# A change to a kernel

A Trainium2 kernel in raw Bass. Each change is traced through the code before it is run; then its result is given, and at the end why.

## The inputs

From the reference program:

~~~python
kernel_name = 'mk_gnn_preln_d2_gnn_r8_2e2e8d'
~~~

The reference program's inputs, by name, type and shape:

~~~text
x: float32 [6250, 160]
src: int32 [200000]
dst: int32 [200000]
edge_attr_3: float32 [200000, 3]
edge_attr_4: float32 [200000, 4]
edge_attr_64: float32 [200000, 64]
node_vec1: float32 [6250, 1]
L0_gnn_W_skip0: float32 [64, 96]
L0_gnn_W_skip1: float32 [32, 32]
L0_gnn_W_nl0: float32 [64, 64]
L0_gnn_W_nl1: float32 [32, 32]
L0_gnn_W_fc1: float32 [64, 64]
L0_gnn_W_fc2: float32 [64, 224]
L0_gnn_W_out_s: float32 [96, 96]
L0_gnn_W_out_v: float32 [128, 32]
L1_gnn_lin1_ws: float32 [64, 64]
L1_gnn_lin1_wv: float32 [32, 32]
L1_gnn_fc_w1: float32 [64, 64]
L1_gnn_fc_w2: float32 [64, 224]
L1_gnn_sc_ws: float32 [64, 96]
L1_gnn_sc_wv: float32 [32, 32]
L1_gnn_lin2_ws: float32 [96, 96]
L1_gnn_lin2_wv: float32 [128, 32]
~~~

## The kernel

This version passes the check below. Parts that the changes do not touch are left out, as marked.

~~~python
import numpy as np
import concourse.bass as bass
from concourse import mybir
from contextlib import ExitStack
FP32 = mybir.dt.float32
INT32 = mybir.dt.int32
ALU = mybir.AluOpType
ACT = mybir.ActivationFunctionType
AX = mybir.AxisListType
P = 125
NODES = 6250
EDGES = 200000
S_CH, V_CH = 64, 32
CH = S_CH + 3 * V_CH
NT = NODES // P
NB = 5
STEPS = NT // NB
G = 8
GROUPS = EDGES // (P * G)
HID = 64
WCOLS = 224
MSG = 96 + 3 * 128
OUT = 96 + 3 * V_CH
FEATS = 352
ROW = 256
SUMS = 2 * 97
X_ROUNDS = ((4, 5), (6, 7), (0, 1), (2, 3))
NEAR = 64
ACCS = 4
ACC_ROWS = NODES + 2 * P
LANES = 128
WINDOW = 128
ZERO_PARTS = 6
ZERO_COLS = ACC_ROWS * OUT // 128 // ZERO_PARTS
PAST_COLS = (ACC_ROWS - NODES) * OUT // 128
MAPS = CH + OUT
MAPS_A = MAPS - 2 * V_CH
BANK = 512
W_SS, W_VV, W_SV, W_DOT, W_CROSS = 0, 64, 96, 160, 192
def bc(ap, axis, n):
    ap = ap.unsqueeze(axis)
    shape = list(ap.shape)
    shape[axis] = n
    return ap.to_broadcast(shape)
def due(n, least=1):
    return not isinstance(n, int) or n >= least
def loop(engine, first, end, body, peel=1):
    for i in range(first, first + peel):
        body(i)
    with engine.Fori(first + peel, end) as i:
        body(i)
def exists(i):
    return not isinstance(i, int) or i >= 0
class Phase:
    pass
def allocate(nc, ctx):
    k = Phase()
    def sb(name, shape, dt=FP32):
        return ctx.enter_context(nc.sbuf_tensor(name, shape, dt))
    k.zero = sb("zero", [128, ZERO_COLS])
    k.zeroed = [ctx.enter_context(nc.semaphore(f"zeroed{l}")) for l in (0, 1)]
# ... lines 62 to 67 left out
    k.iota_row = sb("iota_row", [128, WINDOW])
# ... lines 69 to 82 left out
    k.banks = [ctx.enter_context(nc.psum_tensor(f"bank{n}", [128, BANK], FP32)) for n in range(8)]
    k.table = [nc.dram_tensor(f"table{l}", [NODES, CH], FP32).ap() for l in (0, 1)]
    k.x1 = nc.dram_tensor("x1", [P, NT * CH], FP32).ap()
    k.spans = nc.dram_tensor("spans", [GROUPS // 2, 8], FP32).ap()
    k.rhat = nc.dram_tensor("rhat", [P, GROUPS * G * 3], FP32).ap()
    k.acc = [[nc.dram_tensor(f"acc{l}_{n}", [ACC_ROWS, OUT], FP32).ap() for n in range(ACCS)]
             for l in (0, 1)]
    return k
def zero_part(engine, k, layer, n, m):
    view = k.acc[layer][n].rearrange("r c -> (r c)").rearrange("(p f) -> p f", p=128)
    engine.dma_start(view[:, m * ZERO_COLS:(m + 1) * ZERO_COLS], k.zero[:, :]).then_inc(k.zeroed[layer], 16)
def zero_past_nodes(engine, k, layer):
    rows = k.acc[layer][0][NODES:ACC_ROWS, :].rearrange("r c -> (r c)").rearrange("(p f) -> p f", p=128)
    engine.dma_start(rows, k.zero[:, 0:PAST_COLS]).then_inc(k.zeroed[layer], 16)
ZEROINGS = (ACCS - 1) * ZERO_PARTS + 1
def setup_phase(nc, k, w, ea3, attr, dst_col):
    ctx = ExitStack()
    with ctx:
        def sb(name, shape, dt=FP32):
            return ctx.enter_context(nc.sbuf_tensor(name, shape, dt))
        def sem(name):
            return ctx.enter_context(nc.semaphore(name))
        CHUNKS = 4
        EC = GROUPS * G // CHUNKS
# ... lines 107 to 111 left out
        PART = GROUPS // 2
# ... lines 113 to 136 left out
            sem("last"))
# ... lines 138 to 201 left out
        def _(act):
            for c in range(CHUNKS):
                act.wait_ge(s_sum, c + 1)
                if c:
                    act.wait_ge(s_unit, c)
                nc.scalar.activation(nrm[:, :], ss[:, :], ACT.Sqrt).then_inc(s_norm, 1)
        @block.tensor
        def _(pe):
            pe.wait_ge(s_mask, 5)
            pe.wait_ge(s_ends_p, 8)
            for c in range(8):
                nc.tensor.transpose(k.banks[c][0:PART, 0:P], ends_p[:, c, :], k.ident[0:P, 0:P]).then_inc(s_ends_ps, 1)
        @block.vector
        def _(dve):
# ... lines 216 to 251 left out
            def parts(x):
                return x.rearrange("p (e g) -> p e g", e=4)
            def near_parts(x):
                return x.rearrange("p (e g h) -> p e g h", e=4, h=2)
# ... lines 256 to 282 left out
            nc.vector.scalar_tensor_tensor(fits[:, :], widest[:, :], float(WINDOW), near_fits[:, :], ALU.is_lt,
                                           ALU.mult).then_inc(s_last, 1)
            dve.wait_ge(s_last, 6)
            nc.vector.scalar_tensor_tensor(k.narrow[:, :], least_step[:, :], 0.0, fits[:, :], ALU.is_ge, ALU.mult)
# ... lines 287 to 307 left out
def node_phase(nc, k, phase, x_in, x_out):
    combine, project = phase > 0, phase < 2
    ctx = ExitStack()
    with ctx:
        def sb(name, shape, dt=FP32):
            return ctx.enter_context(nc.sbuf_tensor(f"nodes{phase}_{name}", shape, dt))
        def sem(name):
            return ctx.enter_context(nc.semaphore(f"n{phase}_{name}"))
# ... lines 316 to 339 left out
        last = phase - 1
# ... lines 341 to 344 left out
        def upto(n, name):
            return n * len(order) + (order.index(name) + 1)
        PRE = "scaled" if phase == 2 else "pre"
        IN_USED = "x1" if combine else "cent"
        block = ctx.enter_context(nc.Block())
        def choose(engine, program):
            if phase < 2:
                program(ACCS if combine else 0)
                return
            narrow = engine.value_load(k.narrow[0:1, 0:1], min_val=0, max_val=1)
            with engine.If(narrow):
                program(2)
            with engine.Else():
                program(ACCS)
        @block.sync
        def _(sp):
            def program(copies):
                def load(n, b):
                    sp.dma_start(x[b][:, :, :].rearrange("p t c -> p (t c)"),
                                 x_in[:, bass.ds(n * (NB * CH), NB * CH)]).then_inc(in_dma[b], 16)
                    for a in range(copies):
                        sums = k.acc[last][a][0:NODES, :].rearrange("(p t) c -> p (t c)", p=P)
                        sp.dma_start(acc[b][:, a, :, :].rearrange("p t c -> p (t c)"),
                                     sums[:, bass.ds(n * (NB * OUT), NB * OUT)]).then_inc(in_dma[b], 16)
# ... lines 369 to 376 left out
        def _(dve):
            def program(copies):
                def both(i):
                    for b in (0, 1):
# ... lines 381 to 383 left out
                        if combine:
                            A, pre = acc[b], acc[b][:, 0, :, :]
                            if copies == 4:
                                nc.vector.tensor_tensor(A[:, 0:2, :, :].rearrange("p a t c -> p (a t c)"),
                                                        A[:, 0:2, :, :].rearrange("p a t c -> p (a t c)"),
                                                        A[:, 2:4, :, :].rearrange("p a t c -> p (a t c)"),
                                                        ALU.add).then_inc(dve_done, 1)
                                dve.wait_ge(dve_done, upto(n, "pairs"))
                            nc.vector.tensor_tensor(pre, pre, A[:, 1, :, :], ALU.add
                                                    ).then_inc(dve_done, 1 if copies == 4 else 2)
                            dve.wait_ge(dve_done, upto(n, "pre"))
                            if phase == 2:
                                nc.vector.tensor_tensor(
                                    pre, pre, bc(k.attr_c[:, bass.ds(n * NB, NB)], 2, OUT),
                                    ALU.mult).then_inc(dve_done, 1)
                            dve.wait_ge(gated, n + 1)
                            nc.vector.tensor_tensor(y[:, :, 0:S_CH], pre[:, :, 0:S_CH], gate[:, :, 0:S_CH],
                                                    ALU.mult).then_inc(dve_done, 1)
                            for c in range(3):
                                lo = S_CH + V_CH * c
                                ins = nc.vector.tensor_tensor(
                                    y[:, :, lo:lo + V_CH], pre[:, :, 96 + V_CH * c:96 + V_CH * (c + 1)],
                                    gate[:, :, S_CH:96], ALU.mult)
                            ins.then_inc(dve_done, 1)
                            dve.wait_ge(dve_done, upto(n, "vectors"))
                            if due(n):
                                dve.wait_ge(x1_stored, n * 16)
                            nc.vector.tensor_tensor(x1[:, :, :], x[b][:, :, :], y[:, :, :],
                                                    ALU.add).then_inc(dve_done, 1)
                            dve.wait_ge(dve_done, upto(n, "x1"))
                        if project:
                            nc.vector.tensor_reduce(sum_x[:, :], src[:, :, :], AX.X, ALU.add).then_inc(dve_done, 1)
                            dve.wait_ge(dve_done, upto(n, "sum_x"))
                            nc.vector.tensor_scalar(mean[:, :], sum_x[:, :], 1.0 / CH, None,
                                                    ALU.mult).then_inc(dve_done, 1)
                            dve.wait_ge(dve_done, upto(n, "mean"))
                            nc.vector.tensor_tensor(cent[:, :, :], src[:, :, :], bc(mean[:, :], 2, CH),
                                                    ALU.subtract).then_inc(dve_done, 1)
                            dve.wait_ge(dve_done, upto(n, "cent"))
                            nc.vector.tensor_tensor(square[:, :, :], cent[:, :, :], cent[:, :, :],
                                                    ALU.mult).then_inc(dve_done, 1)
                            dve.wait_ge(dve_done, upto(n, "square"))
                            nc.vector.tensor_reduce(sum_sq[:, :], square[:, :, :], AX.X, ALU.add).then_inc(dve_done, 1)
                            dve.wait_ge(dve_done, upto(n, "sum_sq"))
                            nc.vector.tensor_scalar(var[:, :], sum_sq[:, :], 1.0 / CH, 1e-5, ALU.mult,
                                                    ALU.add).then_inc(dve_done, 1)
                            dve.wait_ge(std_ready, n + 1)
                            nc.vector.reciprocal(rstd[:, :], std[:, :]).then_inc(dve_done, 1)
# ... lines 432 to 434 left out
                            nc.vector.scalar_tensor_tensor(h[:, :, :], cent[:, :, :], 0.0, bc(rstd[:, :], 2, CH),
                                                           ALU.max, ALU.mult).then_inc(dve_done, 1)
                loop(dve, 0, STEPS // 2, both)
            choose(dve, program)
        @block.scalar
        def _(act):
            def transposed_out(n):
                act.wait_ge(transposed, n + 1)
                for to, of, rows in ((hT_a, 0, 128), (hT_b, 2, V_CH)):
                    nc.scalar.activation(
                        to[:, 0:4, :].rearrange("r t p -> r (t p)"),
                        k.banks[of][0:rows, 0:4 * P], ACT.Copy).then_inc(hT_ready, 1)
                nc.scalar.activation(hT_a[:, 4, :], k.banks[1][:, 0:P], ACT.Copy).then_inc(hT_ready, 1)
                nc.scalar.activation(hT_b[:, 4, :], k.banks[1][0:V_CH, P:2 * P],
                                     ACT.Copy).then_inc(hT_ready, 1)
            def maps_out(n):
# ... lines 451 to 472 left out
                rows = k.table[phase].rearrange("(p t) c -> p t c", p=P)
                act.dma_start(rows[:, bass.ds(n * NB, NB), :], maps[:, :, 0:CH]).then_inc(table_stored, 16)
                rows = k.acc[phase][0][0:NODES, :].rearrange("(p t) c -> p t c", p=P)
                act.dma_start(rows[:, bass.ds(n * NB, NB), :], maps[:, :, CH:MAPS]).then_inc(skip_stored, 16)
            def both(i):
                for b in (0, 1):
# ... lines 479 to 503 left out
        if project:
            @block.tensor
            def _(pe):
                def step(n):
# ... lines 508 to 510 left out
                    for t in range(NB):
# ... lines 512 to 514 left out
                        ins = nc.tensor.transpose(k.banks[bank][0:V_CH, col:col + P], h[:, t, 128:CH],
                                                  k.ident[0:P, 0:P])
                    ins.then_inc(transposed, 1)
                    pe.wait_ge(hT_ready, (n + 1) * 4)
                    if due(n):
# ... lines 520 to 526 left out
def edge_phase(nc, k, layer, ef, idx, idx_rows, keycol, keys, vec, e0=None):
    ctx = ExitStack()
    with ctx:
        def sb(name, shape, dt=FP32):
            return ctx.enter_context(nc.sbuf_tensor(f"e{layer}_{name}", shape, dt))
        def two(name, shape, dt=FP32):
            return [sb(f"{name}{b}", shape, dt) for b in (0, 1)]
        def sem(name):
            return ctx.enter_context(nc.semaphore(f"e{layer}_{name}"))
        def sems(name, n=2):
            return [sem(f"{name}{m}") for m in range(n)]
# ... lines 538 to 541 left out
        vec_in = two("vec", [P, G, 3])
        hid = two("hid", [128, 4 * P])
        wts = two("wts", [P, G, WCOLS])
        xg = two("xg", [LANES, G, CH])
        msg = two("msg", [P, G, MSG])
        same_in = two("same", [P, G, WINDOW])
# ... lines 548 to 551 left out
        qs = two("q", [P, G, S_CH])
        y = sb("y", [P, G, 3, V_CH])
        d = sb("d", [P, G, 3, V_CH])
        dd = sb("dd", [P, G, V_CH])
        cross = sb("cross", [P, G, 6, V_CH])
# ... lines 557 to 575 left out
        relative = sb("relative", [P, G])
# ... lines 577 to 583 left out
        messages = sems("messages")
        w_psum, w_ready = sems("w_psum"), sems("w_ready")
        slotted, finished, keys_used = sem("slotted"), sem("finished"), sem("keys_used")
        turned_psum, turned_ready = sem("turned_psum"), sem("turned_ready")
# ... lines 588 to 599 left out
        q_ready, spread = slotted, finished
        if layer == 1:
            e0_in = sem("e0_in")
        level, side_level = sem("level"), sem("side_level")
        LAST = GROUPS // 2 - 1
        block = ctx.enter_context(nc.Block())
        def choose(engine, program):
            narrow = engine.value_load(k.narrow[0:1, 0:1], min_val=0, max_val=1)
            with engine.If(narrow):
                program(layer == 0, layer == 1)
            with engine.Else():
                program(False, False)
        def nth(i, b, q):
            return i * 4 + (2 * b + q // 2)
        def pair(i, b, q):
            return i * 8 + (4 * b + q)
        def rounds(i, b, r):
            return (i * 2 + b) * len(X_ROUNDS) + r
        def before(i, b):
            return (i, 0) if b else (i - 1, 1)
        @block.sync
        def _(sp):
            def program(x_window, windowed):
                def load_early(i, b):
                    g = i * 2 + b
                    if not x_window:
                        if due(i):
                            sp.wait_ge(gathered[b], i * (16 * G))
                        sp.dma_start(idx_in[b][0:P, :], idx[:, bass.ds(g * G, G)]).then_inc(indexed[b], 16)
                    if due(i):
                        sp.wait_ge(hid_psum[b], i)
                    sp.dma_start(ef_in[b][:, :], ef[bass.ds(g * 128, 128), :]).then_inc(features[b], 16)
                def load_vectors(i, b):
                    g = i * 2 + b
                    if windowed:
                        if due(i):
                            sp.wait_ge(messages[b], i)
                        sp.dma_start(key_in[b][:, :], keycol[:, bass.ds(g * G, G)]).then_inc(keyed[b], 16)
                        if due(i):
                            sp.wait_ge(spread, i * 2 + (b - 1))
                    else:
                        first = isinstance(i, int) and (i, b) == (1, 0)
                        if due(i):
                            sp.wait_ge(keys_used, 1 if first else i * 2 + (b - 2))
                    sp.dma_start(vec_in[b][:, :, :].rearrange("p g a -> p (g a)"),
                                 vec[:, bass.ds(g * (G * 3), G * 3)]).then_inc(loaded[b], 16)
                def load_keys(i, b):
                    g, b = i * 2 + (b - 1), 1 - b
                    col = keycol[:, bass.ds(g * G, G)]
                    row = keys[bass.ds(g, 1), :].to_broadcast([LANES, G * P])
                    if due(g, 2):
                        sp.wait_ge(keys_used, g - 1)
                    sp.dma_start(keyrow[b][:, :, :].rearrange("p g e -> p (g e)"), row).then_inc(keyed[b], 16)
                    sp.dma_start(key_in[b][:, :], col).then_inc(keyed[b], 16)
                def load_rows(i, b):
                    if due(i):
                        sp.wait_ge(hot_ready, i * 2 + (b - 1))
                    for h in (0, 1):
                        lo = h * (G // 2 * P)
                        sp.dma_start(row_of[b][h * NEAR:(h + 1) * NEAR, :],
                                     idx_rows[bass.ds(i * 2 + b, 1), lo:lo + G // 2 * P]
                                     .to_broadcast([NEAR, G // 2 * P])).then_inc(rows_in[b], 16)
                def load_window(i, b):
                    if due(i):
                        sp.wait_ge(x_psum, (i * 2 + (b - 1)) * len(X_ROUNDS))
                        sp.sem_inc(went_on, 1)
                    for h in (0, 1):
                        first = sp.value_load(k.near_i[0:1, bass.ds(i * 2 + b, 1), h:h + 1]
                                              .rearrange("p g h -> p (g h)"), min_val=0, max_val=NODES - NEAR)
                        sp.dma_start(xw[b][h * NEAR:(h + 1) * NEAR, :],
                                     k.table[layer][bass.ds(first, NEAR), :]).then_inc(window_in[b], 16)
                def store_window(i, b):
                    sp.wait_ge(sums_ready, i * 2 + (b + 1))
                    sp.sem_inc(went_on, 1)
                    if b:
                        sp.wait_ge(win_added[0], (i + 1) * 16)
                    elif due(i):
                        sp.wait_ge(win_added[1], i * 16)
                    sp.sem_inc(went_on, 1)
                    first = sp.value_load(k.base_i[0:1, bass.ds(i * 2 + b, 1)], min_val=0, max_val=NODES - 1)
                    sp.dma_start(k.acc[layer][1][bass.ds(first, WINDOW), :],
                                 win_outs[b][:, :]).then_inc(win_added[b], 16)
# ... lines 682 to 719 left out
                if layer == 0:
                    sp.wait_ge(k.zeroed[1], 16 * (ZERO_PARTS + 1 if x_window else ZEROINGS))
            choose(sp, program)
        @block.gpsimd
        def _(pool):
            def program(x_window, windowed):
                def gather(i, b, j):
                    pool.indirect_dma_start(xg[b][:, j, :], None, k.table[layer],
                                            bass.IndirectOffsetOnAxis(ap=idx_in[b][:, j:j + 1], axis=0)
                                            ).then_inc(gathered[b], 16)
                def before_gathers(i, b):
                    pool.wait_ge(indexed[b], (i + 1) * 16)
                    if due(i):
                        pool.wait_ge(messages[b], i)
                    pool.sem_inc(passed, 1)
                def scatter(i, b, j):
                    if isinstance(i, int) and i + b + j == 0:
                        if layer == 0:
                            pool.wait_ge(k.zeroed[0], 16 * ZEROINGS)
                        pool.wait_ge(lanes_set, 1)
                    if j == 0:
                        pool.wait_ge(slotted, i * 2 + (b + 1))
                    if j >= ACCS:
                        pool.wait_ge(added[b][j - ACCS], (i + 1) * 16)
                    elif b:
                        pool.wait_ge(added[0][j + G - ACCS], (i + 1) * 16)
                    else:
                        if due(i):
                            pool.wait_ge(added[1][j + G - ACCS], i * 16)
                    pool.sem_inc(passed, 1)
                    pool.indirect_dma_start(k.acc[layer][j % ACCS],
                                            bass.IndirectOffsetOnAxis(ap=slot[b][:, j:j + 1], axis=0),
                                            outs[b][:, j, :], None, compute_op=ALU.add).then_inc(added[b][j], 16)
                def gathers_alone(i):
                    for b in (0, 1):
                        before_gathers(i, b)
                        for j in range(G):
                            gather(i, b, j)
                def scatters_alone(i):
                    for b in (0, 1):
                        for j in range(G):
                            scatter(i, b, j)
                def both(i):
                    for b in (0, 1):
                        before_gathers(i, b)
                        for j in range(G):
                            gather(i, b, j)
                            if exists(i - 2):
                                scatter(i - 2, b, j)
# ... lines 769 to 777 left out
                for b in (0, 1):
                    for j in range(G):
                        pool.wait_ge(added[b][j], (LAST + 1) * 16)
            choose(pool, program)
        @block.tensor
        def _(pe):
            def program(x_window, windowed):
                def fc1_of(i, b):
                    pe.wait_ge(features[b], (i + 1) * 16)
                    if due(i) or b:
                        pe.wait_ge(hid_ready[1 - b], i + b)
                    nc.tensor.matmul(hid_ps[:, 0:4 * P], fc1[:, :], ef_in[b][:, :], start=True,
                                     stop=True).then_inc(hid_psum[b], 1)
                def weights_of(i, b, q, j, t):
                    half, cols = 64 * (t // 4), (t % 4) * P
                    return nc.tensor.matmul(w_ps[q % 2][0:P, j * WCOLS:(j + 1) * WCOLS],
                                            hid[b][half:half + 64, cols:cols + P], fc2[half:half + 64, :],
                                            start=True, stop=True)
                def x_of(b, m, t):
                    half, cols = NEAR * (t // 4), (t % 4) * P
                    return nc.tensor.matmul(x_ps[0:P, m * CH:(m + 1) * CH],
                                            hot[b][half:half + NEAR, cols:cols + P],
                                            xw[b][half:half + NEAR, :], start=True, stop=True)
                def weights(i, b, q):
                    if q % 2:
                        return
                    if q == 0:
                        pe.wait_ge(hid_ready[b], i + 1)
                    if due(i) or b or q:
                        pe.wait_ge(w_ready[0], nth(i, b, q))
                        pe.wait_ge(w_ready[1], nth(i, b, q))
                    for j in (0, 1):
                        lower = weights_of(i, b, 0, j, q + j)
                        upper = weights_of(i, b, 1, j, G // 2 + q + j)
                    lower.then_inc(w_psum[0], 1)
                    upper.then_inc(w_psum[1], 1)
# ... lines 814 to 816 left out
                        pe.wait_ge(window_in[b], (i + 1) * 32)
                        pe.wait_ge(hot_ready, i * 2 + (b + 1))
                    if due(i) or b or q > 1:
                        pe.wait_ge(w_ready[q % 2], nth(i, b, q))
                    if due(i) or b or q:
                        pe.wait_ge(x_ready, rounds(i, b, q))
                    for j, t in enumerate(X_ROUNDS[q]):
                        w = weights_of(i, b, q, j, 2 * q + j)
                        x = x_of(b, j, t)
                    w.then_inc(w_psum[q % 2], 1)
                    x.then_inc(x_psum, 1)
                def turn(i, b, q):
                    if q == 0:
                        pe.wait_ge(messages[b], i + 1)
                    if due(i) or b or q:
                        pe.wait_ge(turned_ready, pair(i, b, q) * 2)
                    for j in (0, 1):
                        for c, (lo, size) in enumerate(((0, 96), (96, 128), (224, 128))):
                            ins = nc.tensor.transpose(turned_ps[j][0:size, c * P:(c + 1) * P],
                                                      msg[b][:, 2 * q + j, lo:lo + size], k.ident[0:P, 0:P])
                        ins.then_inc(turned_psum, 1)
                def map_pair(i, b, q):
                    pe.wait_ge(turned_ready, pair(i, b, q) * 2 + 2)
                    if due(i) or b or q:
                        pe.wait_ge(mapped_ready, pair(i, b, q))
                    for j in (0, 1):
                        to = mapped_ps[0:P, j * ROW:(j + 1) * ROW]
                        nc.tensor.matmul(to[:, 0:96], turned[j][0:96, 0, :], out_s[:, :], start=True, stop=True)
                        nc.tensor.matmul(to[:, 96:160], turned[j][:, 1, :], k.map_q[layer][:, :],
                                         start=True, stop=True)
                        ins = nc.tensor.matmul(to[:, 160:224], turned[j][:, 2, :], k.map_yz[layer][:, :],
                                               start=True, stop=True)
                    ins.then_inc(mapped_psum, 1)
                def sum_pair(i, b, q):
                    if q == 0:
                        pe.wait_ge(finished, i * 2 + (b + 1))
                    if due(i) or b or q:
                        pe.wait_ge(sums_ready, pair(i, b, q))
                    for j in (0, 1):
                        row = mapped[b][:, 2 * q + j, :].rearrange("p (h c) -> p h c", h=2)[:, :, 0:97]
                        ins = nc.tensor.matmul(sums_ps[0:P, j * SUMS:(j + 1) * SUMS], same[b][:, 2 * q + j, :],
                                               row, start=True, stop=True)
                    ins.then_inc(sums_psum, 1)
                def agg_window(i, b, j):
                    if j == 0:
                        pe.wait_ge(messages[b], i + 1)
                        pe.wait_ge(spread, i * 2 + (b + 1))
                        if due(i):
                            pe.wait_ge(win_agg[b], i)
                    ins = nc.tensor.matmul(agg_ps[b][:, 0:MSG], same_in[b][:, j, :], msg[b][:, j, :],
                                           start=j == 0, stop=j == G - 1)
                    if j == G - 1:
                        ins.then_inc(summed[b], 1)
                def transposes(i, b):
                    pe.wait_ge(win_agg[b], i + 1)
                    if due(i) or b:
                        pe.wait_ge(turned_ready, i * 2 + b)
                    for c in range(4):
                        lo = 0 if c == 0 else 96 + 128 * (c - 1)
                        ins = nc.tensor.transpose(win_T_ps[:, c * WINDOW:(c + 1) * WINDOW],
                                                  agg_sb[b][:, lo:lo + 128], k.ident[:, :])
                    ins.then_inc(turned_psum, 1)
                def map_window(i, b):
                    pe.wait_ge(turned_ready, i * 2 + (b + 1))
# ... lines 881 to 889 left out
                    for c in range(3):
                        lo = 96 + V_CH * c
                        ins = nc.tensor.matmul(win_out_ps[:, lo:lo + V_CH], winT[b][:, 1 + c, :], out_v[:, :],
                                               start=False, stop=c == 2)
                    ins.then_inc(sums_psum, 1)
                def windows(i, b, next_weights):
                    last = before(i, b)
                    for j in range(G):
                        agg_window(i, b, j)
                        if j % 2:
                            next_weights(j // 2)
                        if j == 2 and exists(last[0]):
                            transposes(*last)
                        if j == 5 and exists(last[0]):
                            map_window(*last)
# ... lines 905 to 918 left out
                def ahead(i, b, q):
                    if x_window:
                        weights_and_x(i, b, q)
                    else:
                        weights(i, b, q)
# ... lines 924 to 927 left out
                def slot(i, b, ahead_too=True):
                    def next_hidden():
                        if ahead_too:
                            fc1_of(i + 1, b)
                    def next_weights(q):
                        if ahead_too:
                            ahead(i + 1, b, q)
                    if windowed:
                        next_hidden()
                        windows(i, b, next_weights)
                    else:
                        pairs(i, b, next_hidden, next_weights)
                def both(i):
                    for b in (0, 1):
                        slot(i, b)
# ... lines 943 to 954 left out
        def _(act):
            def program(x_window, windowed):
                def hidden(i, b):
                    act.wait_ge(hid_psum[b], i + 1)
                    if layer == 0:
                        nc.scalar.activation(hid[b][:, :], hid_ps[:, 0:4 * P], ACT.Relu).then_inc(hid_ready[b], 1)
                    else:
                        nc.scalar.activation(hid[b][:, :], hid_ps[:, 0:4 * P], ACT.Silu,
                                             scale=HID ** -0.5).then_inc(hid_ready[b], 1)
                def weights(i, b, q):
                    if q == 0:
                        if due(i):
                            act.wait_ge(messages[b], i)
                    act.wait_ge(w_psum[q % 2], nth(i, b, q) + 1)
                    first = 2 * q if x_window else G // 2 * (q % 2) + 2 * (q // 2)
                    to = wts[b][:, first:first + 2, :]
                    of = w_ps[q % 2][0:P, 0:2 * WCOLS].rearrange("p (j w) -> p j w", j=2)
                    if layer == 1:
                        for j in (0, 1):
                            nc.scalar.activation(to[:, j, 0:W_SV], of[:, j, 0:W_SV], ACT.Copy,
                                                 scale=e0_all[:, bass.ds((i * 2 + b) * G + (first + j), 1)])
                        to, of = to[:, :, W_SV:WCOLS], of[:, :, W_SV:WCOLS]
                    nc.scalar.activation(to, of, ACT.Copy).then_inc(w_ready[q % 2], 1)
                def spread_q(i, b, tiles):
                    if 0 in tiles:
                        act.wait_ge(q_ready, i * 2 + (b + 1))
                    for j in tiles:
                        for c in range(3):
                            lo = 96 + 128 * c
                            ins = nc.scalar.activation(msg[b][:, j, lo:lo + S_CH], qs[b][:, j, :], ACT.Copy,
                                                       scale=vec_in[b][:, j, c:c + 1])
                    if G - 1 in tiles:
                        ins.then_inc(spread, 1)
                def x_out(i, b, r):
                    tiles = X_ROUNDS[r]
                    act.wait_ge(x_psum, rounds(i, b, r) + 1)
                    nc.scalar.activation(xg[b][0:P, tiles[0]:tiles[-1] + 1, :].rearrange("p j c -> p (j c)"),
                                         x_ps[0:P, 0:len(tiles) * CH], ACT.Copy).then_inc(x_ready, 1)
                def turned_out(i, b, q):
                    if due(i) or b or q:
                        act.wait_ge(mapped_psum, pair(i, b, q))
                    for j in (0, 1):
                        act.wait_ge(turned_psum, pair(i, b, q) * 2 + (j + 1))
                        nc.scalar.activation(turned[j][0:96, 0, :], turned_ps[j][0:96, 0:P], ACT.Copy)
                        nc.scalar.activation(turned[j][:, 1:3, :].rearrange("c m e -> c (m e)"),
                                             turned_ps[j][:, P:3 * P], ACT.Copy).then_inc(turned_ready, 1)
                def mapped_out(i, b, q):
                    if due(i):
                        act.wait_ge(sums_psum, pair(i - 1, b, q) + 1)
                    act.wait_ge(mapped_psum, pair(i, b, q) + 1)
                    nc.scalar.activation(
                        mapped[b][:, 2 * q:2 * q + 2, 0:224],
                        mapped_ps[0:P, :].rearrange("p (j c) -> p j c", j=2)[:, :, 0:224],
                        ACT.Copy).then_inc(mapped_ready, 1)
                def sums_out(i, b, q):
                    if due(i):
                        act.wait_ge(added[b][2 * q], i * 16)
                    if due(i):
                        act.wait_ge(added[b][2 * q + 1], i * 16)
                    act.wait_ge(sums_psum, pair(i, b, q) + 1)
                    sums = sums_ps[0:P, 0:2 * SUMS].rearrange("p (j h c) -> p j h c", j=2, h=2)
                    nc.scalar.activation(mass[b][:, 2 * q:2 * q + 2], sums[:, :, 1, 96], ACT.Copy)
                    nc.scalar.activation(outs[b][0:P, 2 * q:2 * q + 2, :].rearrange("p j (h c) -> p j h c", h=2),
                                         sums[:, :, :, 0:96], ACT.Copy).then_inc(sums_ready, 1)
                def window_steps(i, b):
                    def window_out():
                        act.wait_ge(summed[b], i + 1)
                        nc.scalar.activation(agg_sb[b][:, :], agg_ps[b][:, 0:MSG], ACT.Copy).then_inc(win_agg[b], 1)
                    def transposed_out():
                        act.wait_ge(turned_psum, i * 2 + (b + 1))
                        nc.scalar.activation(winT[b][:, :, :].rearrange("c m e -> c (m e)"), win_T_ps[:, :],
                                             ACT.Copy).then_inc(turned_ready, 1)
                    def rows_out():
                        act.wait_ge(sums_psum, i * 2 + (b + 1))
                        if due(i):
                            act.wait_ge(win_added[b], i * 16)
                        nc.scalar.activation(win_outs[b][:, :], win_out_ps[:, 0:OUT],
                                             ACT.Copy).then_inc(sums_ready, 1)
                    return window_out, transposed_out, rows_out
                def windows(i, b, next_weights, next_spread=True):
                    last = before(i, b)
                    after = (i + 1, 0) if b else (i, 1)
                    moves = window_steps(*last) if exists(last[0]) else ()
                    for q in range(4):
                        if q in (0, 1, 3) and moves:
                            moves[(0, 1, None, 2)[q]]()
                        next_weights(q)
                        if q < 3 and next_spread:
                            spread_q(*after, range(G)[3 * q:3 * q + 3])
# ... lines 1044 to 1057 left out
                def ahead(i, b, q):
                    weights(i, b, q)
                    if x_window:
                        x_out(i, b, q)
# ... lines 1062 to 1069 left out
                def slot(i, b, ahead_too=True):
                    def next_hidden():
                        if ahead_too:
                            hidden(i + 1, b)
                    def next_weights(q):
                        if ahead_too:
                            ahead(i + 1, b, q)
                    if windowed:
                        next_hidden()
                        windows(i, b, next_weights, next_spread=ahead_too or b == 0)
                    else:
                        pairs(i, b, next_hidden, next_weights)
                def both(i):
                    for b in (0, 1):
                        slot(i, b)
# ... lines 1085 to 1096 left out
        def _(dve):
            def program(x_window, windowed):
                tt = nc.vector.tensor_tensor
                def hot_of(i, b):
                    dve.wait_ge(rows_in[b], (i + 1) * 32)
                    if due(i):
                        dve.wait_ge(x_psum, (i * 2 + (b - 1)) * len(X_ROUNDS))
                    nc.vector.tensor_scalar(hot[b][:, :], row_of[b][:, :],
                                            k.near_rows[:, bass.ds(i * 2 + b, 1)], None,
                                            ALU.is_equal).then_inc(hot_ready, 1)
                def moved_of(i, b):
                    if due(i):
                        dve.wait_ge(sums_psum, i * 2 + (b - 1))
                    nc.vector.tensor_scalar(moved_in[b][:, :], k.iota_row[:, :],
                                            k.moved[:, bass.ds(i * 2 + b, 1)], None,
                                            ALU.is_equal).then_inc(moved_ready, 1)
                def products(i, b, last):
                    n = i * 2 + b
                    def reached(l):
                        dve.wait_ge(level, n * 3 + l)
                    W, X, M, e = wts[b], xg[b][0:P, :, :], msg[b], vec_in[b]
                    V = X[:, :, S_CH:CH].rearrange("p g (c m) -> p g c m", c=3)
                    if windowed:
                        MV = M[:, :, 96:MSG].rearrange("p g (c m) -> p g c m", c=3)[:, :, :, S_CH:128]
                    else:
                        MV = M[:, :, 160:FEATS].rearrange("p g (c m) -> p g c m", c=3)
                    dve.wait_ge(loaded[b], (i + 1) * 16)
                    for bank in (0, 1):
                        dve.wait_ge(w_ready[bank], nth(i, b, 2) + 1)
                    if x_window:
                        dve.wait_ge(x_ready, (i * 2 + (b + 1)) * len(X_ROUNDS))
                    else:
                        dve.wait_ge(gathered[b], (i + 1) * (16 * G))
                    if windowed:
                        if due(i):
                            dve.wait_ge(summed[b], i)
                        dve.wait_ge(keyed[b], (i + 1) * 16)
                        nc.vector.tensor_scalar(relative[:, :], key_in[b][:, :], k.base[0:P, bass.ds(n, 1)],
                                                None, ALU.subtract)
                        tt(qs[b][:, :, :], W[:, :, W_SV:W_DOT], X[:, :, 0:S_CH], ALU.mult).then_inc(q_ready, 1)
                    else:
                        if due(i):
                            dve.wait_ge(turned_psum, i * 16 + (8 * b - 8))
                        tt(M[:, :, 96:160], W[:, :, W_SV:W_DOT], X[:, :, 0:S_CH], ALU.mult)
                    tt(d[:, :, :, :], V, bc(e[:, :, :], 3, V_CH), ALU.mult)
                    tt(y[:, :, :, :], V, bc(W[:, :, W_CROSS:WCOLS], 2, 3), ALU.mult)
                    tt(M[:, :, 0:S_CH], W[:, :, W_SS:W_VV], X[:, :, 0:S_CH], ALU.mult)
                    tt(MV[:, :, :, 0:32], V, bc(W[:, :, W_VV:W_SV], 2, 3), ALU.mult).then_inc(level, 1)
                    if x_window and not last:
                        hot_of(i + 1, b)
                    reached(1)
                    tt(cross[:, :, 2:5:2, :], bc(y[:, :, 0, :], 2, 2), bc(e[:, :, 1:3], 3, V_CH), ALU.mult)
                    tt(cross[:, :, 1:4:2, :], bc(y[:, :, 2, :], 2, 2), bc(e[:, :, 0:2], 3, V_CH), ALU.mult)
                    tt(cross[:, :, 0, :], y[:, :, 1, :], bc(e[:, :, 2], 2, V_CH), ALU.mult)
                    tt(cross[:, :, 5, :], y[:, :, 1, :], bc(e[:, :, 0], 2, V_CH), ALU.mult)
                    ins = tt(dd[:, :, :], d[:, :, 0, :], d[:, :, 1, :], ALU.add)
                    ins.then_inc(level, 1)
                    if windowed:
                        tt(same_in[b][:, :, :], bc(k.iota_row[0:P, :], 1, G), bc(relative[:, :], 2, WINDOW),
                           ALU.is_equal)
                    reached(2)
                    tt(dd[:, :, :], dd[:, :, :], d[:, :, 2, :], ALU.add).then_inc(level, 1)
                    tt(MV[:, :, :, 32:64], cross[:, :, 0:3, :], cross[:, :, 3:6, :], ALU.subtract)
                    reached(3)
                    tt(M[:, :, 64:96], dd[:, :, :], W[:, :, W_DOT:W_CROSS], ALU.mult).then_inc(messages[b], 1)
                def finish(i, b):
                    dve.wait_ge(mapped_ready, pair(i, b, 4))
                    part = mapped[b][:, :, 96:128]
                    vectors = mapped[b][:, :, 128:224].rearrange("p g (c m) -> p g c m", c=3)
                    tt(by_e[:, :, :, :], bc(part, 2, 3), bc(kept[b][:, :, :], 3, V_CH),
                       ALU.mult).then_inc(side_level, 1)
                    dve.wait_ge(side_level, max(1, 2 * (i * 2 + b)) if isinstance(i, int) else i * 4 + 2 * b)
                    tt(vectors, vectors, by_e[:, :, :, :], ALU.add).then_inc(finished, 1)
                def same_keys(i, b):
                    keys_c = key_in[b][:, :]
                    dve.wait_ge(keyed[b], (i + 1) * 32)
                    if due(i):
                        dve.wait_ge(sums_psum, pair(i - 1, b, 4))
                    tt(same[b][:, :, :], keyrow[b][0:P, :, :], bc(keys_c, 2, P), ALU.is_equal)
                    nc.vector.tensor_scalar(away[b][:, :], keys_c, -1.0, k.trash[0:P, 0:1],
                                            ALU.mult, ALU.add).then_inc(keys_used, 1)
                def slots(i, b):
                    dve.wait_ge(sums_ready, pair(i, b, 4))
                    dve.wait_ge(keys_used, i * 2 + (b + 1))
                    nc.vector.scalar_tensor_tensor(move[b][:, :], mass[b][:, :], k.limit[:, 0:1], away[b][:, :],
                                                   ALU.is_lt, ALU.mult).then_inc(side_level, 1)
                    last = isinstance(i, int) and (i, b) == (LAST, 1)
                    dve.wait_ge(side_level, i * 4 + (2 * b + (2 if last else 3)))
                    nc.vector.tensor_scalar(slot[b][0:P, :], move[b][:, :], -1.0, k.trash[0:P, 0:1],
                                            ALU.mult, ALU.add).then_inc(slotted, 1)
                def both(i, last=False):
                    for b in (0, 1):
# ... lines 1189 to 1209 left out
                ins = nc.vector.memset(win_outs[1][:, :], 0.0)
                ins.then_inc(lanes_set, 1)
                if x_window:
                    hot_of(0, 0)
# ... lines 1214 to 1226 left out
_WEIGHTS = {
# ... lines 1228 to 1234 left out
def build(nc, t, out):
    ctx = ExitStack()
    with ctx:
        k = allocate(nc, ctx)
        w = {l: {name: t[full] for name, full in _WEIGHTS[l].items()} for l in (0, 1)}
        setup_phase(nc, k, w, t["ea3"], t["attr"], t["dst_col"])
        node_phase(nc, k, 0, t["x"], None)
        edge_phase(nc, k, 0, t["ef"], t["dst_col"], t["dst_row"], t["src_col"], t["src_row"], k.rhat)
        node_phase(nc, k, 1, t["x"], k.x1)
        edge_phase(nc, k, 1, t["ef"], t["src_col"], t["src_row"], t["dst_col"], t["dst_row"], t["e1"], t["e0"])
        node_phase(nc, k, 2, k.x1, out)
def kernel(**inputs):
# ... lines 1247 to 1249 left out
    def by_component(x):
        v = x[:, S_CH:].reshape(-1, V_CH, 3).transpose(0, 2, 1).reshape(-1, 3 * V_CH)
        return np.concatenate([x[:, :S_CH], v], 1)
    def by_tile(e):
        return e.reshape(GROUPS, G, P, -1).transpose(2, 0, 1, 3)
# ... lines 1255 to 1270 left out
    aps = {name: nc.dram_tensor(f"in_{name}", v.shape, mybir.dt.from_np(v.dtype), kind="ExternalInput").ap()
           for name, v in host.items()}
    out = nc.dram_tensor("out", [P, NT * CH], FP32, kind="ExternalOutput").ap()
# ... lines 1274 to 1279 left out
~~~

## The check

Each version is built for the chip and then run in the instruction-level simulator with its race detector on. The run must end, and the outputs must be finite and agree with the reference within bounds. A version can fail by a data race, a semaphore race, a deadlock, NaN or inf, wrong values, a read of memory that it has not written, or a refusal by the build. The simulator fills memory that was never written with NaN and refuses most reads of bytes that still belong to an earlier tile. The race detector takes semaphore waits and drains, with what follows from them, as order. Queue order serves between TensorE's matmuls and transposes, except in the row-tile case below; on another engine it does not order a compute instruction's write after an earlier compute instruction's read, whatever the distance. It also counts as data races, when nothing orders them, two engines on one PSUM bank and 32-partition quadrant, reads included; two matmuls from different row tiles of one tiling mode into one bank and quadrant; and two Pool instructions in which different Q7 cores both read or both write the same 16 partitions, the cores being counted from each operand's start partition. A wait on an engine's compute instruction covers its earlier compute instructions. Most reads of SBUF or PSUM bytes last written under another tensor's name are refused, padding included.

## Change 1, to the kernel above

~~~diff
--- before.py
+++ after.py
@@ -633,7 +633,7 @@
                     g = i * 2 + b
                     if windowed:
                         if due(i):
-                            sp.wait_ge(messages[b], i)
+                            sp.wait_ge(messages[b], i * 2)
                         sp.dma_start(key_in[b][:, :], keycol[:, bass.ds(g * G, G)]).then_inc(keyed[b], 16)
                         if due(i):
                             sp.wait_ge(spread, i * 2 + (b - 1))
@@ -730,7 +730,7 @@
                 def before_gathers(i, b):
                     pool.wait_ge(indexed[b], (i + 1) * 16)
                     if due(i):
-                        pool.wait_ge(messages[b], i)
+                        pool.wait_ge(messages[b], i * 2)
                     pool.sem_inc(passed, 1)
                 def scatter(i, b, j):
                     if isinstance(i, int) and i + b + j == 0:
@@ -826,8 +826,8 @@
                     w.then_inc(w_psum[q % 2], 1)
                     x.then_inc(x_psum, 1)
                 def turn(i, b, q):
-                    if q == 0:
-                        pe.wait_ge(messages[b], i + 1)
+                    if q % 2 == 0:
+                        pe.wait_ge(messages[b], i * 2 + (q // 2 + 1))
                     if due(i) or b or q:
                         pe.wait_ge(turned_ready, pair(i, b, q) * 2)
                     for j in (0, 1):
@@ -859,7 +859,7 @@
                     ins.then_inc(sums_psum, 1)
                 def agg_window(i, b, j):
                     if j == 0:
-                        pe.wait_ge(messages[b], i + 1)
+                        pe.wait_ge(messages[b], i * 2 + 2)
                         pe.wait_ge(spread, i * 2 + (b + 1))
                         if due(i):
                             pe.wait_ge(win_agg[b], i)
@@ -964,7 +964,7 @@
                 def weights(i, b, q):
                     if q == 0:
                         if due(i):
-                            act.wait_ge(messages[b], i)
+                            act.wait_ge(messages[b], i * 2)
                     act.wait_ge(w_psum[q % 2], nth(i, b, q) + 1)
                     first = 2 * q if x_window else G // 2 * (q % 2) + 2 * (q // 2)
                     to = wts[b][:, first:first + 2, :]
@@ -1112,14 +1112,6 @@
                                             ALU.is_equal).then_inc(moved_ready, 1)
                 def products(i, b, last):
                     n = i * 2 + b
-                    def reached(l):
-                        dve.wait_ge(level, n * 3 + l)
-                    W, X, M, e = wts[b], xg[b][0:P, :, :], msg[b], vec_in[b]
-                    V = X[:, :, S_CH:CH].rearrange("p g (c m) -> p g c m", c=3)
-                    if windowed:
-                        MV = M[:, :, 96:MSG].rearrange("p g (c m) -> p g c m", c=3)[:, :, :, S_CH:128]
-                    else:
-                        MV = M[:, :, 160:FEATS].rearrange("p g (c m) -> p g c m", c=3)
                     dve.wait_ge(loaded[b], (i + 1) * 16)
                     for bank in (0, 1):
                         dve.wait_ge(w_ready[bank], nth(i, b, 2) + 1)
@@ -1133,32 +1125,45 @@
                         dve.wait_ge(keyed[b], (i + 1) * 16)
                         nc.vector.tensor_scalar(relative[:, :], key_in[b][:, :], k.base[0:P, bass.ds(n, 1)],
                                                 None, ALU.subtract)
-                        tt(qs[b][:, :, :], W[:, :, W_SV:W_DOT], X[:, :, 0:S_CH], ALU.mult).then_inc(q_ready, 1)
+                        tt(qs[b][:, :, :], wts[b][:, :, W_SV:W_DOT], xg[b][0:P, :, 0:S_CH],
+                           ALU.mult).then_inc(q_ready, 1)
+                    elif due(i):
+                        dve.wait_ge(turned_psum, i * 16 + (8 * b - 8))
+                    for half in (0, 1):
+                        half_products(i, b, half)
+                        if half == 0 and x_window and not last:
+                            hot_of(i + 1, b)
+                def half_products(i, b, half):
+                    n = i * 2 + b
+                    tiles = slice(G // 2 * half, G // 2 * (half + 1))
+                    def reached(l):
+                        dve.wait_ge(level, n * 6 + (3 * half + l))
+                    W, X, M, e = wts[b][:, tiles, :], xg[b][0:P, tiles, :], msg[b][:, tiles, :], vec_in[b][:, tiles, :]
+                    D, Y, C, DD = d[:, tiles, :, :], y[:, tiles, :, :], cross[:, tiles, :, :], dd[:, tiles, :]
+                    V = X[:, :, S_CH:CH].rearrange("p g (c m) -> p g c m", c=3)
+                    if windowed:
+                        MV = M[:, :, 96:MSG].rearrange("p g (c m) -> p g c m", c=3)[:, :, :, S_CH:128]
                     else:
-                        if due(i):
-                            dve.wait_ge(turned_psum, i * 16 + (8 * b - 8))
+                        MV = M[:, :, 160:FEATS].rearrange("p g (c m) -> p g c m", c=3)
                         tt(M[:, :, 96:160], W[:, :, W_SV:W_DOT], X[:, :, 0:S_CH], ALU.mult)
-                    tt(d[:, :, :, :], V, bc(e[:, :, :], 3, V_CH), ALU.mult)
-                    tt(y[:, :, :, :], V, bc(W[:, :, W_CROSS:WCOLS], 2, 3), ALU.mult)
+                    tt(D, V, bc(e, 3, V_CH), ALU.mult)
+                    tt(Y, V, bc(W[:, :, W_CROSS:WCOLS], 2, 3), ALU.mult)
                     tt(M[:, :, 0:S_CH], W[:, :, W_SS:W_VV], X[:, :, 0:S_CH], ALU.mult)
                     tt(MV[:, :, :, 0:32], V, bc(W[:, :, W_VV:W_SV], 2, 3), ALU.mult).then_inc(level, 1)
-                    if x_window and not last:
-                        hot_of(i + 1, b)
+                    if windowed:
+                        tt(same_in[b][:, tiles, :], bc(k.iota_row[0:P, :], 1, G // 2),
+                           bc(relative[:, tiles], 2, WINDOW), ALU.is_equal)
                     reached(1)
-                    tt(cross[:, :, 2:5:2, :], bc(y[:, :, 0, :], 2, 2), bc(e[:, :, 1:3], 3, V_CH), ALU.mult)
-                    tt(cross[:, :, 1:4:2, :], bc(y[:, :, 2, :], 2, 2), bc(e[:, :, 0:2], 3, V_CH), ALU.mult)
-                    tt(cross[:, :, 0, :], y[:, :, 1, :], bc(e[:, :, 2], 2, V_CH), ALU.mult)
-                    tt(cross[:, :, 5, :], y[:, :, 1, :], bc(e[:, :, 0], 2, V_CH), ALU.mult)
-                    ins = tt(dd[:, :, :], d[:, :, 0, :], d[:, :, 1, :], ALU.add)
-                    ins.then_inc(level, 1)
-                    if windowed:
-                        tt(same_in[b][:, :, :], bc(k.iota_row[0:P, :], 1, G), bc(relative[:, :], 2, WINDOW),
-                           ALU.is_equal)
+                    tt(C[:, :, 2:5:2, :], bc(Y[:, :, 0, :], 2, 2), bc(e[:, :, 1:3], 3, V_CH), ALU.mult)
+                    tt(C[:, :, 1:4:2, :], bc(Y[:, :, 2, :], 2, 2), bc(e[:, :, 0:2], 3, V_CH), ALU.mult)
+                    tt(C[:, :, 0, :], Y[:, :, 1, :], bc(e[:, :, 2], 2, V_CH), ALU.mult)
+                    tt(C[:, :, 5, :], Y[:, :, 1, :], bc(e[:, :, 0], 2, V_CH), ALU.mult)
+                    tt(DD, D[:, :, 0, :], D[:, :, 1, :], ALU.add).then_inc(level, 1)
                     reached(2)
-                    tt(dd[:, :, :], dd[:, :, :], d[:, :, 2, :], ALU.add).then_inc(level, 1)
-                    tt(MV[:, :, :, 32:64], cross[:, :, 0:3, :], cross[:, :, 3:6, :], ALU.subtract)
+                    tt(DD, DD, D[:, :, 2, :], ALU.add).then_inc(level, 1)
+                    tt(MV[:, :, :, 32:64], C[:, :, 0:3, :], C[:, :, 3:6, :], ALU.subtract)
                     reached(3)
-                    tt(M[:, :, 64:96], dd[:, :, :], W[:, :, W_DOT:W_CROSS], ALU.mult).then_inc(messages[b], 1)
+                    tt(M[:, :, 64:96], DD, W[:, :, W_DOT:W_CROSS], ALU.mult).then_inc(messages[b], 1)
                 def finish(i, b):
                     dve.wait_ge(mapped_ready, pair(i, b, 4))
                     part = mapped[b][:, :, 96:128]
~~~

### Trace

**Step 1. The hunks in order.**
- `load_vectors` (sync, windowed): wait on `messages[b]` becomes `i * 2`; guards `key_in[b]`.
- `before_gathers` (Pool): same rescaling; guards `xg[b]`.
- `turn` (TensorE): waits at q = 0 and q = 2 for `i * 2 + (q // 2 + 1)`; guards reads of `msg[b]`.
- `agg_window` (TensorE): `i * 2 + 2`; reads `same_in[b]` and `msg[b]`.
- ACT `weights`: `i * 2`; guards `wts[b]`, and `xg[b]` through `x_out`.
- `products`: the body moves to `half_products`, called twice. `level` targets become `n * 6 + (3 * half + l)`, and `messages[b]` rises twice per visit. The non-windowed product into `M[:, :, 96:160]` is split by tiles. `hot_of` moves after half 0. The `same_in` product moves from between level 2 and `reached(2)` to before `reached(1)`, and reads `relative[:, tiles]`.

**Step 2. Do the `messages` counts agree?** Each `half_products` ends in `tt(M[:, :, 64:96], DD, ...).then_inc(messages[b], 1)`, so visit (i, b) leaves `2i + 2`. A reload at i = 1 waits for 2, which is both halves of visit 0. At i = 50 it waits for 100, both halves of visit 49. At the last i, 99, it waits for 198. `agg_window` at i = 0 waits for 2 and at i = 99 for 200. All of these match full completion.

**Step 3. Can `turn` read tiles not yet made?** It reads `msg[b][:, 2 * q + j, ...]`. q = 0 and 1 read tiles 0 to 3, and the wait at q = 0 is `2i + 1`, half 0 complete. q = 2 and 3 read tiles 4 to 7 behind `2i + 2`. The half-1 writes touch other tiles, so the early transposes do not meet them. Closed by `tiles = slice(G // 2 * half, G // 2 * (half + 1))`.

**Step 4. Do the level counts agree?** A half increments at `MV[..., 0:32]`, at the first DD add and at the second DD add. n = 0, half 0 waits for 1, 2, 3; half 1 for 4, 5, 6. n = 1 starts at 7. At n = 100 half 0 waits for 601, 602, 603, and at n = 199 half 1 ends at 1200. Every wait names an increment already issued ahead of it, so no deadlock comes from here.

**Step 5. Do d, y, cross and dd stay ordered?** D and Y are read by products behind `reached(1)`. C is read behind `reached(2)`, and DD by the last product behind `reached(3)`. For reuse at n + 1, the reads of Y precede the second level increment and the last read of D is the third one's instruction. `reached(3)` has covered both before the next write to D or Y of the same tiles. C is read after the third increment was issued, yet its next write stands behind a later `reached(1)`, which covers earlier DVE work. The same holds for DD. These pairs are ordered.

**Step 6. Are shapes and operands legal?** `e` is [125, 4, 3], so `bc(e, 3, V_CH)` is [125, 4, 3, 32], the shape of V and D. `C[:, :, 2:5:2, :]` is [125, 4, 2, 32], matching both inputs. `bc(k.iota_row[0:P, :], 1, G // 2)` and `bc(relative[:, tiles], 2, WINDOW)` are [125, 4, 128], matching `same_in[b][:, tiles, :]`. All are SBUF operands starting at partition 0. Nothing grows in space.

**Step 7. Does the non-windowed overwrite of `msg[b]` keep its guard?** `elif due(i): dve.wait_ge(turned_psum, i * 16 + (8 * b - 8))` stands before both halves. At (1, 0) it waits for 8, all eight transpose increments of (0, 0). At (50, 1) it waits for 800, visits 0 to 99, which includes (49, 1). The buffer is free.

**Step 8. Does the moved `hot_of` matter?** It runs once, between halves, with its own waits on `rows_in` and `x_psum`. TensorE issues `weights_and_x` ahead using `hot_ready`. Those lines are partly left out, but the prior-round transposes in `turn` need half 0, which is complete without `hot_of`. Its `x_psum` target at (1, 0) is 0 · 4 + 4 · (−1 + 2) = 4, that is the first visit's rounds, unchanged from before. No cycle appears in the printed lines.

**Step 9. Is the moved `same_in` product ordered after `relative`?** In the windowed program, DVE issues per visit:
1. `nc.vector.tensor_scalar(relative[:, :], key_in[b][:, :], ...)`, with no increment;
2. the `qs` product, incrementing `q_ready`;
3. `half_products(i, b, 0)`: D, Y, `M[:, :, 0:S_CH]`, then MV with `.then_inc(level, 1)`;
4. `tt(same_in[b][:, tiles, :], ..., bc(relative[:, tiles], 2, WINDOW), ALU.is_equal)`;
5. `reached(1)`.

At n = 0 the waits on `loaded`, `w_ready`, `gathered` and `keyed` all come before item 1. None stands between items 1 and 4. `hot_of` could bring a wait, but it needs `x_window` and comes after half 0. The first wait that covers the write of `relative` is `reached(1)`, value 1, one line too late. At n = 100 the wait for 601 is likewise behind the read. Half 1 reads `relative[:, 4:8]` after half 0's `reached(3)`, so only half 0 is exposed. In the old order the product stood behind `reached(1)`, on an increment later than the write of `relative`, which ordered it.

**Step 10. Could queue order on DVE close it?** The Trainium skill's VectorE page states that the DRAIN does not make a same-engine read-after-write safe. It also says one intervening DVE op removed the measured staleness, and here five intervene. So stale bytes on silicon are doubtful. The check, however, takes semaphore waits and drains as order and grants queue order only to TensorE, so the pair stays unordered. The explicit sentence for other engines concerns a write after a read, which leaves some doubt about this direction at a distance.

**Step 11. Is this program reached?** Windowed code runs for layer 1 when `narrow` is set: `program(layer == 0, layer == 1)`. The lines that derive it are partly left out and depend on the edges. Without it only the non-windowed path runs, which steps 3 to 8 find sound.

**Step 12. Other reuse in the windowed path.** `relative` is rewritten at n + 1 after half 1's `reached(1)`, so its old reads are covered. `same_in[b]` is rewritten after `summed[b] >= i`. `key_in[b]` is reloaded after `messages[b] >= 2i`. These close.

**Step 13. Weighing.** Counts, shapes and reuse hold. The one fault is the write of `relative` against half 0's `same_in` read in layer 1, on every visit of the windowed program and on every schedule. The forecast is a data race on `relative`; doubt remains over the branch taken and over how the detector treats a distant DVE read-after-write.

Verdict before the run: it fails with a data race (chance of passing: 23 in 100).

### Result

The version failed with a data race.

~~~text
RaceCondition: Single-core race (core 0)
READ(e1_relative) without proper synchronization with prior op WRITE(e1_relative) which is DVE instruction #7133, but this READ is only synchronized with DVE instructions through #7132.
Prior Instruction I-11441 : DVE TensorScalarPtr wait:S[e1_keyed0]>=16 out=[dt.float32@e1_relative_set:[[8, 125], [1, 8]]] in=[dt.int32@e1_key0_set:[[8, 125], [1, 8]], dt.float32@base_set:[[200, 125], [1, 1]]] op0=AluOpType.subtract reverse0=False op1=AluOpType.bypass reverse1=False apply_transpose=False is_tensor_scalar_addr=False is_scalar_tensor_tensor=False is_tensor_tensor_scan=False negate_second_output=False 
Current Instruction I-11447 : DVE TensorTensor out=[dt.float32@e1_same0_set:[[1024, 125], [1, 512]]] in=[dt.float32@iota_row_set:[[128, 125], [0, 4], [1, 128]], dt.float32@e1_relative_set:[[8, 125], [1, 4], [0, 128]]] op=AluOpType.is_equal 
~~~

## Trying a fix

Step 9 found it: I-11441, DVE instruction #7133, writes `e1_relative` behind `e1_keyed0` >= 16, and I-11447 reads four tiles of it into `e1_same0`, with cover only through #7132. The repair puts `reached(1)` before that read.

~~~diff
--- before.py
+++ after.py
@@ -1151,8 +1151,8 @@
                     tt(M[:, :, 0:S_CH], W[:, :, W_SS:W_VV], X[:, :, 0:S_CH], ALU.mult)
                     tt(MV[:, :, :, 0:32], V, bc(W[:, :, W_VV:W_SV], 2, 3), ALU.mult).then_inc(level, 1)
+                    reached(1)
                     if windowed:
                         tt(same_in[b][:, tiles, :], bc(k.iota_row[0:P, :], 1, G // 2),
                            bc(relative[:, tiles], 2, WINDOW), ALU.is_equal)
-                    reached(1)
                     tt(C[:, :, 2:5:2, :], bc(Y[:, :, 0, :], 2, 2), bc(e[:, :, 1:3], 3, V_CH), ALU.mult)
                     tt(C[:, :, 1:4:2, :], bc(Y[:, :, 2, :], 2, 2), bc(e[:, :, 0:2], 3, V_CH), ALU.mult)
~~~

`reached(1)` waits for an increment issued after the write of `relative`, so the read is ordered. The `same_in` product then precedes the second level increment, so `reached(2)` covers its reads before the next rewrite, and `messages[b]` still covers its output for `agg_window`. No count changes. The remaining risk is a later fault in the windowed program that this first visit's race hid, or a left-out line that counts `messages`. Chance of passing: 88 in 100.

The patched version passed the check.

The run confirms that waiting before the read clears the race and that no further fault shows in the simulator; the patched version was not run on a chip. The patch cures the fault. Each half's `same_in` product can no longer be issued ahead of that half's first level wait; the rest of the change stays. Placing the product just before `reached(2)`, as in the original order, would also do.

## Why change 1 failed

By the stated check, and the message bears it out, a DVE read after a DVE write needs a wait or a drain between them, even with five instructions between. Before the change, `reached(1)` stood ahead of the `same_in` product and was that wait.

On a chip, the Trainium skill's VectorE page reports that one intervening DVE op removed the measured staleness, so harm is unlikely. This pair on a chip: not run.

The trace in hindsight. The forecast was right, and step 9 decided it.

Step 12 is false: "`relative` is rewritten at n + 1 after half 1's `reached(1)`, so its old reads are covered". In the failing version that wait is on the MV increment, issued before the `same_in` read. The first wait that covers the read is `reached(2)`, on the DD add; it still precedes the rewrite, so no second fault follows.

The result settles two doubts: the windowed branch of layer 1 was taken (step 11), and the detector objects to a DVE read-after-write at this distance (step 10). Step 8 rested partly on left-out lines and named only half 0, although `turn` at q = 2 waits for half 1, which DVE issues after `hot_of`; the patched version's pass shows no deadlock there.

To carry over. When an instruction is moved relative to a semaphore wait, list each operand's last writer, including small ones written without an increment before a helper is called. Then find, before the read, a drain or a wait that orders it after that write; between two TensorE instructions queue order can serve.
